# A change to a kernel

A Trainium2 kernel in raw Bass. Each change is traced through the code before it is run; then its result is given, and at the end why.

## The inputs

From the reference program:

~~~python
kernel_name = 'mk_early_fusion_d2_tok_img1024_r4_7502e7'
~~~

The reference program's inputs, by name, type and shape:

~~~text
x: float32 [32, 3, 224, 224]
txt: float32 [32, 77, 256]
L0_tok_W: float32 [768, 256]
L0_attn_Wq: float32 [1024, 256]
L0_attn_Wk: float32 [256, 256]
L0_attn_Wv: float32 [256, 256]
L0_attn_Wo: float32 [256, 1024]
L0_ffn_U1: float32 [256, 64]
L0_ffn_V1: float32 [64, 1024]
L0_ffn_b1: float32 [1024]
L0_ffn_U2: float32 [1024, 64]
L0_ffn_V2: float32 [64, 256]
L0_ffn_b2: float32 [256]
L1_attn_Wq: float32 [16, 256, 16]
L1_attn_Wk: float32 [16, 256, 16]
L1_attn_Wv: float32 [16, 256, 16]
L1_attn_gn_weight: float32 [256]
L1_attn_gn_bias: float32 [256]
L1_attn_Wout: float32 [256, 256]
L1_ffn_gate_w: float32 [256, 8]
L1_ffn_gate_b: float32 [8]
L1_ffn_expert_w: float32 [8, 256, 512]
L1_ffn_expert_b: float32 [8, 512]
L1_ffn_out_w: float32 [512, 256]
L1_ffn_out_b: float32 [256]
~~~

## The kernel

This version passes the check below. Parts that the changes do not touch are left out, as marked.

~~~python
import concourse.bass as bass
import numpy as np
from concourse import mybir
from contextlib import ExitStack
F32 = mybir.dt.float32
F32R = mybir.dt.float32r
U32 = mybir.dt.uint32
ALU = mybir.AluOpType
ACT = mybir.ActivationFunctionType
B, IMG_TOK, TXT_TOK, D = 32, 196, 77, 256
S = IMG_TOK + TXT_TOK
SP = S + 1
P = 128
CH = [(0, 128), (128, 128), (256, S - 256)]
PATCH_F = 768
FK = PATCH_F // P
NH, NKV, HD = 16, 4, 64
CAP = 30.0
D_FF, RANK = 1024, 64
MF = D_FF // P
RP = 8
NE, EH = 8, 512
# ... lines 23 to 26 left out
TW = S + 1 - 256
def build(nc, xT, txt, consts, w, out):
    ctx = ExitStack()
    with ctx:
        def sb(name, shape, dt=F32):
            return ctx.enter_context(nc.sbuf_tensor(name, shape, dt))
        def sem(name):
            return ctx.enter_context(nc.semaphore(name))
# ... lines 35 to 41 left out
        wq = halves("wq", [P, 2, NH * HD])
        wk = halves("wk", [P, 2, 2 * NKV * HD])
        wv = halves("wv", [P, 2, NKV * HD])
        wo = halves("wo", [P, 8, D])
        u1 = halves("u1", [P, 2, P])
        v1 = halves("v1", [P, D_FF])
        rwq = halves("rwq", [P, 2, D])
        rwk = halves("rwk", [P, 2, D])
# ... lines 50 to 57 left out
        wout = sb("wout", [P, 2, D])
# ... lines 59 to 65 left out
        tmask = sb("tmask", [CH[2][1], TW])
# ... lines 67 to 73 left out
        banks = ctx.enter_context(nc.psum_tensor("banks", [P, 8, 512], F32))
        psum = [banks[:, n, :] for n in range(8)]
        S_BANK, O_BANK, D_BANK, Y = psum[0:2], psum[2], psum[3], psum[4:8]
        QKV_BANK = [psum[0], psum[1], Y[0], Y[3]]
        def three(x, w):
            return ((x[0], w[0]), (x[0], w[1]), (x[1], w[0]))
        stage1 = ExitStack()
        with stage1:
            def sb1(name, shape, dt=F32):
                return stage1.enter_context(nc.sbuf_tensor(name, shape, dt))
# ... lines 84 to 119 left out
            def _(sp):
# ... lines 121 to 133 left out
            def _(pool):
# ... lines 135 to 148 left out
            def _(pe):
                pe.wait_ge(w_lo, 1)
                def embed(i, k, reuse):
# ... lines 152 to 156 left out
                    for t, (x, y, f) in enumerate(pairs):
                        mm = nc.tensor.matmul(psum[k][:, 0:D], x[:, k % 2, f, :], y[:, f, :], start=(t == 0), stop=(t == len(pairs) - 1))
# ... lines 159 to 166 left out
                for n in range(2 * NE):
# ... lines 168 to 171 left out
                    for t in range(4):
                        mm = nc.tensor.matmul(psum[n % 4][:, 0:D], ewT[:, e % 2, t, kd * P:(kd + 1) * P], ow[:, t, :],
                                              start=(t == 0), stop=(t == 3))
                    mm.then_inc(fuse_ps, 1)
                for t in range(4):
                    mm = nc.tensor.matmul(psum[4][0:NE, 0:D], ebT[:, t, :], ow[:, t, :], start=(t == 0), stop=(t == 3))
                mm.then_inc(fuse_ps, 1)
            @block.vector
            def _(dve):
# ... lines 181 to 215 left out
            def _(act):
# ... lines 217 to 256 left out
        with stage2:
            def sb2(name, shape, dt=F32):
                return stage2.enter_context(nc.sbuf_tensor(name, shape, dt))
            def sem2(name):
                return stage2.enter_context(nc.semaphore(name))
            h_in = sb2("h_in", [P, 3, D])
            h = sb2("h", [P, 3, D])
            h_out = sb2("h_out", [P, 3, D])
            st = {n: sb2(f"ln_st{n}", [P, 3, 6]) for n in (1, 2, 3)}
            mv = {n: sb2(f"ln_mv{n}", [P, 3, 2]) for n in (1, 2, 3)}
            ve = {n: sb2(f"ln_ve{n}", [P, 3]) for n in (1, 2, 3)}
            rs = {n: sb2(f"ln_rs{n}", [P, 3]) for n in (1, 2, 3)}
            xn = {n: sb2(f"xn{n}", [P, 3, D]) if n == 2 else h_in for n in (1, 2)}
            xt = {n: (sb2(f"xt_hi{n}", [P, 2, SP], F32R), sb2(f"xt_lo{n}", [P, 2, SP], F32R)) for n in (1, 2)}
            xn[3], xt[3] = xn[2], xt[2]
            qt = (sb2("qt_hi", [P, 8, SP], F32R), sb2("qt_lo", [P, 8, SP], F32R))
            kt = (sb2("kt_hi", [P, NKV, SP], F32R), sb2("kt_lo", [P, NKV, SP], F32R))
# ... lines 274 to 280 stand in the diff
            pt = sb2("pt", [P, SP], F32R)
            gelu = sb2("gelu", [P, MF, SP])
            qf = sb2("qf", [P, SP])
            rq = sb2("rq", [P, 2, 2, SP])
            rk = sb2("rk", [P, 2, SP])
            rkt = sb2("rkt", [P, 2, D])
            rv = sb2("rv", [P, 3, RP, 2, 32])
            state = sb2("state", [P, 4, P])
            rs_sb = [sb2("rs_sb", [P, 4, 2, 2, P]),
                     gelu[:, :, :].rearrange("p m t -> p (m t)")[:, 0:16 * P].rearrange("p (r m e q) -> p r m e q", r=4, m=2, e=2)]
            ct = sb2("ct", [P, 2, SP])
            gst = sb2("gst", [P, 2, 6])
            gmv = sb2("gmv", [P, 2, 2])
            gsq = sb2("gsq", [P, 2])
# ... lines 295 to 300 left out
            gms = sb2("gms", [P, 2])
            gbi = sb2("gbi", [P, 2])
            zeroed = sem2("zeroed")
            hin_in = sem2("hin_in")
            h_in_dma = sem2("h_in_dma")
            hout_dma = sem2("hout_dma")
            ln_mv = {n: sem2(f"ln_mv_done{n}") for n in (1, 2, 3)}
            ln_rs = {n: sem2(f"ln_rs_done{n}") for n in (1, 2, 3)}
            xn_done = {n: sem2(f"xn_done{n}") for n in (1, 2, 3)}
            xt_ps = {n: sem2(f"xt_ps{n}") for n in (1, 2, 3)}
            xt_act = {n: sem2(f"xt_act{n}") for n in (1, 2, 3)}
            xt_dve = {n: sem2(f"xt_dve{n}") for n in (1, 2, 3)}
            oproj_ps, att_added = sem2("oproj_ps"), sem2("att_added")
            qkv_ps, qk_hi, qk_lo, v_saved = (sem2(n) for n in ("qkv_ps", "qk_hi", "qk_lo", "v_saved"))
# ... lines 315 to 320 stand in the diff
            qf_ps, qf_saved = sem2("qf_ps"), sem2("qf_saved")
            b2_added, ffo_ps, ffn_added = sem2("b2_added"), sem2("ffo_ps"), sem2("ffn_added")
            rq_ps, rq_saved = sem2("rq_ps"), sem2("rq_saved")
            rk_ps, rk_saved = sem2("rk_ps"), sem2("rk_saved")
            rv_ps, rv_saved = sem2("rv_ps"), sem2("rv_saved")
            rkt_ps, rkt_saved = sem2("rkt_ps"), sem2("rkt_saved")
            state_ps, state_saved = sem2("state_ps"), sem2("state_saved")
            rs_ps, rs_masked = sem2("rs_ps"), sem2("rs_masked")
            rpv_ps, ct_saved = sem2("rpv_ps"), sem2("ct_saved")
            gn_ps, gn_dve, gn_pool, cn_done = sem2("gn_ps"), sem2("gn_dve"), sem2("gn_pool"), sem2("cn_done")
            wo_ps, ret_added = sem2("wo_ps"), sem2("ret_added")
            XT_BANK = {1: 6, 2: 4, 3: 5}
# ... lines 333 to 342 stand in the diff
            def turns(eng, turn):
                turn(0, False, True)
                turn(1, True, True)
# ... lines 346 to 350 left out
            def _(sp):
                def load(dst, n, s):
# ... lines 353 to 355 left out
                    sp.dma_start(dst[:, 0, :], h_img[bass.ds(r, P), :]).then_inc(s, 16)
                    sp.dma_start(dst[0:k, 1, :], h_img[bass.ds(r + P, k), :]).then_inc(s, 16)
                    sp.dma_start(dst[k:P, 1, :], txt[bass.ds(t, P - k), :]).then_inc(s, 16)
                    sp.dma_start(dst[0:CH[2][1], 2, :], txt[bass.ds(t + P - k, CH[2][1]), :]).then_inc(s, 16)
                def turn(i, prev, nxt):
# ... lines 361 to 368 left out
                    else:
                        sp.wait_ge(ret_added, 3 * (i - 1) + 3)
                        store(i - 1)
                def store(n):
                    sp.dma_start(h_ret[bass.ds(n * S, 2 * P), :].rearrange("(c p) d -> p c d", p=P), h_out[:, 0:2, :])\
                        .then_inc(hout_dma, 16)
                    sp.dma_start(h_ret[bass.ds(n * S + 2 * P, CH[2][1]), :], h_out[0:CH[2][1], 2, :]).then_inc(hout_dma, 16)
# ... lines 376 to 379 left out
            def _(pool):
                def ln_pow(n, e):
                    pool.wait_ge(ln_mv[n], 3 * e + 3)
                    nc.gpsimd.tensor_tensor(ve[n][:, :], mv[n][:, :, 1], eps[:, :], ALU.add).then_inc(ln_rs[n], 1)
                    pool.wait_ge(ln_rs[n], 2 * e + 1)
                    nc.gpsimd.tensor_tensor(rs[n][:, :], ve[n][:, :], half[:, :], ALU.pow).then_inc(ln_rs[n], 1)
# ... lines 386 to 402 stand in the diff
                            pool.wait_ge(xn_done[2], 3 * a + 3)
                            nc.gpsimd.tensor_tensor(h[:, 0:2, :], h[:, 0:2, :], b2[:, None, :].to_broadcast([P, 2, D]), ALU.add)\
                                .then_inc(b2_added, 1)
                            nc.gpsimd.tensor_tensor(h[0:CH[2][1], 2, :], h[0:CH[2][1], 2, :], b2[0:CH[2][1], :], ALU.add)\
                                .then_inc(b2_added, 1)
                        if hh == 3 and nxt:
# ... lines 409 to 421 stand in the diff
                        .then_inc(ot_lo, 1)
                pool.wait_ge(zeroed, ZEROED)
                ln_pow(1, 0)
                turns(pool, turn)
            @block.scalar
            def _(act):
                def ln_evac(n, e):
                    act.wait_ge(xt_ps[n], e + 1)
                    nc.scalar.activation(xt[n][0][:, :, 0:S], banks[:, XT_BANK[n]:XT_BANK[n] + 2, 0:S], ACT.Copy).then_inc(xt_act[n], 1)
# ... lines 431 to 449 stand in the diff
                            if hh >= 4:
                                act.wait_ge(pv_ps, NH * i + hh - 3)
                            nc.scalar.activation(probs[:, hh % 4, :], S_BANK[hh % 2][:, 0:420], ACT.Tanh,
# ... lines 453 to 479 stand in the diff
                        for m in range(4 * hh - 8, 4 * hh - 4):
# ... lines 481 to 489 stand in the diff
                                cp = nc.scalar.activation(
# ... lines 491 to 498 stand in the diff
                                             ACT.Copy).then_inc(ct_saved, 1)
                    if hh == 14:
                        act.wait_ge(gn_dve, 12 * a + 12)
                        for m in range(2):
                            nc.scalar.activation(ct[:, m, 0:S], ct[:, m, 0:S], ACT.Identity,
                                                 scale=gsc[:, m:m + 1], bias=gbi[:, m:m + 1]).then_inc(cn_done, 1)
                act.wait_ge(zeroed, ZEROED)
                ln_evac(1, 0)
                turns(act, turn)
            @block.vector
            def _(dve):
                for t in [x[:, :, S:SP].bitcast(F32) for n in (1, 2) for x in xt[n]] + [
                          rv[:, :, :, :, :], mv[1][:, :, :], mv[2][:, :, :], mv[3][:, :, :], ct[:, :, :]]:
                    nc.vector.memset(t, 0.0).then_inc(zeroed, 1)
                nc.vector.memset(v[:, :, :, :], 1.0).then_inc(zeroed, 1)
                def ln_stats(n, e, src):
# ... lines 515 to 517 left out
                    for c, (_, r) in enumerate(CH):
                        nc.vector.bn_aggr(mv[n][0:r, c, :], st[n][0:r, c, :]).then_inc(ln_mv[n], 1)
                def ln_apply(n, e, src):
                    dve.wait_ge(ln_rs[n], 2 * e + 2)
                    for c, (_, r) in enumerate(CH):
                        nc.vector.tensor_scalar(xn[n][0:r, c, :], src[0:r, c, :], mv[n][0:r, c, 0:1], rs[n][0:r, c:c + 1],
                                                ALU.subtract, ALU.mult).then_inc(xn_done[n], 1)
                def ln_evac(n, e):
                    dve.wait_ge(xt_act[n], e + 1)
                    nc.vector.tensor_tensor(xt[n][1][:, :, 0:S], banks[:, XT_BANK[n]:XT_BANK[n] + 2, 0:S],
                                            xt[n][0][:, :, 0:S].bitcast(F32), ALU.subtract).then_inc(xt_dve[n], 1)
# ... lines 529 to 588 stand in the diff
                                nc.vector.tensor_tensor(rq[:, m, e, :], RQ_BANK[m][:, 0:SP], dec_q[:, m, e, :], ALU.mult)\
                                    .then_inc(rq_saved, 1)
# ... lines 591 to 601 stand in the diff
                    for u in RS_AT.get(hh, ()):
                        dve.wait_ge(rs_ps, 9 * a + u + 1)
                        c = u // 4
                        n = CH[c][1]
                        if u == 8:
                            dve.wait_ge(rpv_ps, 3 * a + 1)
                            nc.vector.tensor_tensor(
                                rs_sb[0][0:n].rearrange("p r m e q -> p (r m e) q")[:, :, 0:n], RS_BANK(u)[0:n, 0:16 * n].rearrange("p (h q) -> p h q", q=n),
                                tri[0:n, None, 0:n].to_broadcast([n, NH, n]), ALU.mult).then_inc(rs_masked, 1)
                        else:
# ... lines 612 to 618 stand in the diff
                            nc.vector.bn_stats(gst[:, m, :], ct[:, m, 0:S]).then_inc(gn_dve, 1)
                        dve.drain()
                        for m in range(2):
                            nc.vector.bn_aggr(gmv[:, m, :], gst[:, m, :]).then_inc(gn_dve, 1)
                        dve.wait_ge(gn_dve, g + 4)
# ... lines 624 to 629 stand in the diff
                        nc.vector.tensor_tensor(gmm[:, :], gm[:, :, 0], gm[:, :, 0], ALU.mult).then_inc(gn_dve, 1)
                        dve.wait_ge(gn_dve, g + 8)
                        nc.vector.tensor_tensor(gvar[:, :], gm[:, :, 1], gmm[:, :], ALU.subtract).then_inc(gn_dve, 1)
                        dve.wait_ge(gn_pool, 2 * a + 2)
                        nc.vector.tensor_tensor(gsc[:, :], grs[:, :], gnw[:, :], ALU.mult).then_inc(gn_dve, 1)
                        dve.wait_ge(gn_dve, g + 10)
                        nc.vector.tensor_tensor(gms[:, :], gm[:, :, 0], gsc[:, :], ALU.mult).then_inc(gn_dve, 1)
                        dve.wait_ge(gn_dve, g + 11)
                        nc.vector.tensor_tensor(gbi[:, :], gnb[:, :], gms[:, :], ALU.subtract).then_inc(gn_dve, 1)
                    if hh == 15:
                        if not isinstance(a, int) or a > 0:
                            dve.wait_ge(hout_dma, 32 * a)
                        for c, (_, r) in enumerate(CH):
                            dve.wait_ge(wo_ps, 3 * a + c + 1)
                            nc.vector.tensor_tensor(h_out[0:r, c, :], Y[1 + c][0:r, 0:D], h[0:r, c, :], ALU.add).then_inc(ret_added, 1)
# ... lines 645 to 651 left out
            def _(pe):
                mm = nc.tensor.matmul
                def ln_transpose(n, e):
                    pe.wait_ge(xn_done[n], 3 * e + 3)
                    for k in range(2):
                        for c, (t, r) in enumerate(CH):
                            last = nc.tensor.transpose(psum[XT_BANK[n] + k][:, t:t + r], xn[n][0:r, c, k * P:(k + 1) * P], ident[0:r, 0:r])
                    last.then_inc(xt_ps[n], 1)
                def xt_ready(n, e):
                    pe.wait_ge(xt_dve[n], e + 1)
                def project(dst, pairs):
                    for t, (x, y) in enumerate(pairs):
                        last = mm(dst, x, y, start=(t == 0), stop=(t == len(pairs) - 1))
                    return last
                def features(dst, weight, cols, x):
                    return project(dst, [(w[:, k, cols[0]:cols[1]], y[:, k, :]) for k in range(2) for w, y in three(weight, x)])
                def tokens(dst, x, t, r, weight):
                    return project(dst, [(y[:, k, t:t + r], w[:, k, :]) for k in range(2) for y, w in three(x, weight)])
                def scores(i, hh):
                    g, j, s = hh // 4, hh // 2, 64 * (hh % 2)
                    if hh >= 2:
                        pe.wait_ge(cap_done, NH * i + hh - 1)
                    project(S_BANK[hh % 2][:, 0:SP], [(k[s:s + 64, g, 0:P], q[s:s + 64, j, :]) for k, q in three(kt, qt)])
                    project(S_BANK[hh % 2][:, SP:420], [(k[s:s + 64, g, P:2 * P], q[s:s + 64, j, P:SP]) for k, q in three(kt, qt)])\
                        .then_inc(score_ps, 1)
                def weighted(i, hh):
                    g, odd = hh // 4, hh % 2
# ... lines 679 to 685 stand in the diff
                        right = (probs[:, hh % 4, 0:SP], probs[:, hh % 4, SP:420], tail_p[:, hh % 2, hh // 2, :])[c]
                        last = mm(psum[2 + odd][:, t:SP], left, right, start=(c == 0), stop=(c == 2))
                    last.then_inc(pv_ps, 1)
                def turn(i, prev, nxt):
# ... lines 690 to 719 stand in the diff
                            last = project(psum[2 + hh % 2][0:r, hh // 2 * TW:(hh // 2 + 1) * TW],
# ... lines 721 to 763 stand in the diff
                            else:
                                pe.wait_ge(rk_saved, 2 * a + 1)
                            tokens(RV_BANK[c][0:r, 0:D], xt[3], t, r, rwv).then_inc(rv_ps, 1)
                        for c in range(2):
                            if c == 0:
                                pe.wait_ge(rk_saved, 2 * a + 2)
                            else:
# ... lines 771 to 777 stand in the diff
                            for m in range(2):
                                n = 2 * c + m
                                last = mm(Y[0][:, n * P:(n + 1) * P], rkt[:, c, m * P:(m + 1) * P], heads_of(c, m), start=True, stop=True)
                        last.then_inc(state_ps, 1)
                    for u in RS_AT.get(hh, ()):
# ... lines 783 to 787 left out
                        t, r = CH[c]
                        pairs = [pr + 4 * m for pr in range(4) for m in range(2)] if u == 8 else (u % 4, u % 4 + 4)
                        for n, pr in enumerate(pairs):
                            m, q = pr // 4, 32 * (pr % 4)
                            if n in (2, 4, 6):
                                pe.drain()
# ... lines 794 to 821 stand in the diff
                        pe.wait_ge(state_saved, a + 1)
                    else:
                        pe.wait_ge(ct_saved, 3 * a + c)
                    pe.wait_ge(rs_masked, 9 * a + (4, 8, 9)[c])
                    for m in range(2):
                        o = m * D
                        for cc in range(c):
                            for e in range(2):
                                mm(Y[0][:, o:o + r], state[:, 2 * cc + m, :], rq[:, m, e, t:t + r],
                                   start=(cc == 0 and e == 0), stop=False, skip_group_check=True)
                        for q in range(4):
                            pr = 4 * m + q
                            for e in range(2):
                                last = mm(Y[0][32 * q:32 * q + 32, o:o + r], rv[0:r, c, pr, e, :], rs_sb[c % 2][0:r, q, m, e, 0:r],
                                          start=(c == 0 and e == 0), stop=(e == 1), skip_group_check=True)
                    last.then_inc(rpv_ps, 1)
# ... lines 838 to 841 left out
        with stage3:
            def sb3(name, shape, dt=F32):
                return stage3.enter_context(nc.sbuf_tensor(name, shape, dt))
            def sem3(name):
                return stage3.enter_context(nc.semaphore(name))
# ... lines 847 to 871 left out
            XB, LB, HB, BB, EBK = psum[0], psum[1], psum[2], psum[3], psum[4:8]
# ... lines 873 to 875 left out
            def _(sp):
# ... lines 877 to 889 left out
            def _(pool):
# ... lines 891 to 900 left out
            def _(act):
# ... lines 902 to 923 left out
            def _(dve):
# ... lines 925 to 929 left out
                def normalise(n, k, r):
                    dve.wait_ge(e_rs, 2 * n + 2)
                    nc.vector.tensor_scalar(exn[0:r, k, :], eh[0:r, k, :], emv[0:r, k, 0:1], ers[0:r, k:k + 1],
                                            ALU.subtract, ALU.mult).then_inc(e_xn, 1)
# ... lines 934 to 988 left out
            def _(pe):
                mm = nc.tensor.matmul
                def turn_x(n, k, r):
                    pe.wait_ge(e_xn, n + 1)
                    for kk in range(2):
                        last = nc.tensor.transpose(XB[:, kk * P:kk * P + r], exn[0:r, k, kk * P:(kk + 1) * P], ident[0:r, 0:r])
                    last.then_inc(ext_ps, 1)
                def logits(n, k, r):
# ... lines 997 to 999 left out
                    for t, (x, g, kk) in enumerate(terms):
                        last = mm(LB[0:r, 0:NE], x[:, k, kk, 0:r], g[:, kk, :], start=(t == 0), stop=(t == 7))
# ... lines 1002 to 1049 left out
        "wq": tiles(g["L0_attn_Wq"].T), "wk": tiles(np.concatenate([wkT, wkT], 2).reshape(D, 2 * NKV * HD)),
        "wv": tiles(g["L0_attn_Wv"].T), "wo": tiles(g["L0_attn_Wo"].T),
# ... lines 1052 to 1054 left out
        "rwq": tiles(heads(g["L1_attn_Wq"])), "rwk": tiles(heads(g["L1_attn_Wk"])), "rwv": tiles(heads(g["L1_attn_Wv"])),
        "gnw": g["L1_attn_gn_weight"].reshape(2, P).T, "gnb": g["L1_attn_gn_bias"].reshape(2, P).T,
        "wout": tiles(g["L1_attn_Wout"]), "gate_w": tiles(g["L1_ffn_gate_w"]),
# ... lines 1058 to 1094 left out
~~~

## The check

Each version is built for the chip and then run in the instruction-level simulator with its race detector on. The run must end, and the outputs must be finite and agree with the reference within bounds. A version can fail by a data race, a semaphore race, a deadlock, NaN or inf, wrong values, a read of memory that it has not written, or a refusal by the build. The simulator fills memory that was never written with NaN and refuses most reads of bytes that still belong to an earlier tile. The race detector takes semaphore waits and drains, with what follows from them, as order. Queue order serves between TensorE's matmuls and transposes, except in the row-tile case below; on another engine it does not order a compute instruction's write after an earlier compute instruction's read, whatever the distance. It also counts as data races, when nothing orders them, two engines on one PSUM bank and 32-partition quadrant, reads included; two matmuls from different row tiles of one tiling mode into one bank and quadrant; and two Pool instructions in which different Q7 cores both read or both write the same 16 partitions, the cores being counted from each operand's start partition. A wait on an engine's compute instruction covers its earlier compute instructions. Most reads of SBUF or PSUM bytes last written under another tensor's name are refused, padding included.

## Change 1, to the kernel above

~~~diff
--- before.py
+++ after.py
@@ -274,7 +274,7 @@
             v = sb2("v", [P, 3, 2 * NKV + 1, HD])
             probs = sb2("probs", [P, 4, 420])
             tail_p = sb2("tail_p", [CH[2][1], 2, NH // 2, TW])
-            den = sb2("den", [P, SP])
+            den = sb2("den", [P, 2, SP])
             ot_f = sb2("ot_f", [P, 2, SP])
             ot = (sb2("ot_hi", [P, 8, SP], F32R), sb2("ot_lo", [P, 8, SP], F32R))
             pt_hi = sb2("pt_hi", [P, SP], F32R)
@@ -315,6 +315,7 @@
             tail_ps, tail_act, tail_done = sem2("tail_ps"), sem2("tail_act"), sem2("tail_done")
             score_ps, cap_done, exp_done, prob_done = (sem2(n) for n in ("score_ps", "cap_done", "exp_done", "prob_done"))
             pv_ps, den_saved, inv_done = sem2("pv_ps"), sem2("den_saved"), sem2("inv_done")
+            pv_saved = sem2("pv_saved")
             ot_done, ot_hi, ot_lo = sem2("ot_done"), sem2("ot_hi_done"), sem2("ot_lo_done")
             p_ps, p_hi, p_saved = sem2("p_ps"), sem2("p_hi"), sem2("p_saved")
             ff_ps, gelu_done = sem2("ff_ps"), sem2("gelu_done")
@@ -333,10 +334,10 @@
             RV_BANK = (Y[3], Y[0], Y[1])
             def qkv_bank(u):
                 return QKV_BANK[u % 4]
-            OP_BANK = (Y[1], Y[2], Y[0])
+            OP_BANK = (Y[1][:, 0:D], Y[2][:, 0:D], Y[2][:, D:2 * D])
             ZEROED = 10
             RQ_BANK, RK_BANK, RKT_BANK = (Y[3], Y[0]), (Y[1], Y[2]), (Y[2], Y[3])
-            RS_AT = {9: (0, 1), 10: (2, 3), 11: (4, 5), 12: (6, 7, 8)}
+            RS_AT = {8: (0, 1), 9: (2, 3), 10: (4, 5), 11: (6, 7, 8)}
             def RS_BANK(u):
                 return Y[1 + u % 3]
             block = stage2.enter_context(nc.Block())
@@ -386,17 +387,19 @@
                 def turn(i, prev, nxt):
                     a = i - 1
                     if prev:
+                        attention_lo(a, 7)
                         ln_pow(2, a)
-                    if nxt is not None:
-                        pool.wait_ge(tail_act, 2 * i + 2)
-                        nc.gpsimd.tensor_tensor(tail_p[:, :, :, :].rearrange("p e h q -> p (e h) q"),
-                                                tail_p[:, :, :, :].rearrange("p e h q -> p (e h) q"),
-                                                tmask[:, None, :].to_broadcast([CH[2][1], NH, TW]), ALU.mult).then_inc(tail_done, 1)
                     for hh in range(NH):
                         if nxt is not None:
                             pool.wait_ge(exp_done, NH * i + hh + 1)
                             nc.gpsimd.tensor_tensor(probs[:, hh % 4, 0:W0], probs[:, hh % 4, 0:W0], pmask[:, :], ALU.mult)\
                                 .then_inc(prob_done, 1)
+                            if hh == 0:
+                                pool.wait_ge(tail_act, 2 * i + 2)
+                                nc.gpsimd.tensor_tensor(tail_p[:, :, :, :].rearrange("p e h q -> p (e h) q"),
+                                                        tail_p[:, :, :, :].rearrange("p e h q -> p (e h) q"),
+                                                        tmask[:, None, :].to_broadcast([CH[2][1], NH, TW]), ALU.mult)\
+                                    .then_inc(tail_done, 1)
                             if hh % 2 and hh >= 3:
                                 attention_lo(i, hh // 2 - 1)
                         if hh == 1 and prev:
@@ -409,13 +412,11 @@
                             ln_pow(1, i + 1)
                         if hh == 5 and prev:
                             ln_pow(3, a)
-                        if hh == 14 and prev:
+                        if hh == 13 and prev:
                             pool.wait_ge(gn_dve, 12 * a + 9)
                             nc.gpsimd.tensor_tensor(gve[:, :], gvar[:, :], eps[:, 0:2], ALU.add).then_inc(gn_pool, 1)
                             pool.wait_ge(gn_pool, 2 * a + 1)
                             nc.gpsimd.tensor_tensor(grs[:, :], gve[:, :], half[:, 0:2], ALU.pow).then_inc(gn_pool, 1)
-                    if nxt is not None:
-                        attention_lo(i, 7)
                 def attention_lo(i, j):
                     pool.wait_ge(ot_hi, 8 * i + j + 1)
                     nc.gpsimd.tensor_tensor(ot[1][:, j, :], ot_f[:, j % 2, :], ot[0][:, j, :].bitcast(F32), ALU.subtract)\
@@ -431,19 +432,19 @@
                 def turn(i, prev, nxt):
                     a = i - 1
                     if nxt is not None:
-                        for u in range(12):
+                        for u in range(15):
                             act.wait_ge(qkv_ps, 15 * i + u + 1)
-                            dst = qt[0][:, u, :] if u < 8 else kt[0][:, u - 8, :]
-                            nc.scalar.activation(dst, qkv_bank(u)[:, 0:SP], ACT.Copy).then_inc(qk_hi, 1)
-                        for c, (_, r) in enumerate(CH):
-                            act.wait_ge(qkv_ps, 15 * i + 13 + c)
-                            nc.scalar.activation(v[0:r, c, 1::2, :], qkv_bank(12 + c)[0:r, 0:NKV * HD].rearrange("p (g d) -> p g d", g=NKV),
-                                                 ACT.Copy).then_inc(v_saved, 1)
-                        act.wait_ge(tail_ps, i + 1)
-                        nc.scalar.activation(tail_p[:, :, :, :], banks[0:CH[2][1], 2:4, 0:NH // 2 * TW].rearrange("p e (h q) -> p e h q", q=TW),
-                                             ACT.Tanh, scale=HD ** -0.5 / CAP).then_inc(tail_act, 1)
-                        act.wait_ge(tail_act, 2 * i + 1)
-                        nc.scalar.activation(tail_p[:, :, :, :], tail_p[:, :, :, :], ACT.Exp, scale=CAP).then_inc(tail_act, 1)
+                            if 8 <= u < 11:
+                                r = CH[u - 8][1]
+                                nc.scalar.activation(v[0:r, u - 8, 1::2, :], qkv_bank(u)[0:r, 0:NKV * HD].rearrange("p (g d) -> p g d", g=NKV),
+                                                     ACT.Copy).then_inc(v_saved, 1)
+                            else:
+                                dst = qt[0][:, u, :] if u < 8 else kt[0][:, u - 11, :]
+                                nc.scalar.activation(dst, qkv_bank(u)[:, 0:SP], ACT.Copy).then_inc(qk_hi, 1)
+                            if u == 3 and prev:
+                                attention_hi(a, 7)
+                    else:
+                        attention_hi(a, 7)
                     for hh in range(NH):
                         if nxt is not None:
                             act.wait_ge(score_ps, NH * i + hh + 1)
@@ -453,27 +454,37 @@
                                                  scale=HD ** -0.5 / CAP).then_inc(cap_done, 1)
                             act.wait_ge(cap_done, NH * i + hh + 1)
                             nc.scalar.activation(probs[:, hh % 4, :], probs[:, hh % 4, :], ACT.Exp, scale=CAP).then_inc(exp_done, 1)
-                            if hh % 2 == 0 and hh:
-                                denominators(i, hh // 2 - 1)
+                            if hh == 0:
+                                act.wait_ge(tail_ps, i + 1)
+                                nc.scalar.activation(tail_p[:, :, :, :], banks[0:CH[2][1], 2:4, 0:NH // 2 * TW].rearrange("p e (h q) -> p e h q", q=TW),
+                                                     ACT.Tanh, scale=HD ** -0.5 / CAP).then_inc(tail_act, 1)
+                                act.wait_ge(tail_act, 2 * i + 1)
+                                nc.scalar.activation(tail_p[:, :, :, :], tail_p[:, :, :, :], ACT.Exp, scale=CAP).then_inc(tail_act, 1)
+                            elif hh % 2 == 0:
+                                pair_out(i, hh // 2 - 1)
                             if hh % 2 and hh >= 3:
                                 attention_hi(i, hh // 2 - 1)
                         if prev:
                             rest(hh, a)
-                        if hh == 6 and nxt:
+                        if hh == 5 and nxt:
                             ln_evac(1, i + 1)
                     if nxt is not None:
-                        denominators(i, 7)
-                        attention_hi(i, 7)
-                def denominators(i, j):
+                        pair_out(i, 7)
+                def pair_out(i, j):
                     act.wait_ge(pv_ps, NH * i + 2 * j + 2)
-                    nc.scalar.activation(den[0:64, :], O_BANK[64:128, 0:SP], ACT.Copy)
-                    nc.scalar.activation(den[64:128, :], D_BANK[0:64, 0:SP], ACT.Copy).then_inc(den_saved, 1)
+                    if j >= 2 or not isinstance(i, int) or i > 0:
+                        act.wait_ge(ot_lo, 8 * i + j - 1)
+                    nc.scalar.activation(den[0:64, j % 2, :], O_BANK[64:128, 0:SP], ACT.Copy)
+                    nc.scalar.activation(den[64:128, j % 2, :], D_BANK[0:64, 0:SP], ACT.Copy).then_inc(den_saved, 1)
+                    nc.scalar.activation(ot_f[0:64, j % 2, :], O_BANK[0:64, 0:SP], ACT.Copy)
+                    nc.scalar.activation(ot_f[64:128, j % 2, :], D_BANK[64:128, 0:SP], ACT.Copy).then_inc(pv_saved, 1)
                 def attention_hi(i, j):
                     act.wait_ge(ot_done, 8 * i + j + 1)
                     nc.scalar.activation(ot[0][:, j, :], ot_f[:, j % 2, :], ACT.Copy).then_inc(ot_hi, 1)
                 def rest(hh, a):
+                    if hh == 0:
+                        ln_evac(2, a)
                     if hh == 1:
-                        ln_evac(2, a)
                         act.wait_ge(p_ps, a + 1)
                         nc.scalar.activation(pt_hi[:, :], Y[2][:, 0:SP], ACT.Copy).then_inc(p_hi, 1)
                     if hh in (2, 3):
@@ -481,9 +492,9 @@
                             act.wait_ge(ff_ps, MF * a + m + 1)
                             nc.scalar.activation(gelu[:, m, :], Y[(3 + m) % 4][:, 0:SP], ACT.Gelu_apprx_tanh,
                                                  bias=b1[:, m:m + 1]).then_inc(gelu_done, 1)
+                    if hh == 6:
+                        ln_evac(3, a)
                     if hh == 7:
-                        ln_evac(3, a)
-                    if hh == 8:
                         for c, (_, n) in enumerate(CH):
                             act.wait_ge(rv_ps, 3 * a + c + 1)
                             for e in range(2):
@@ -491,8 +502,8 @@
                                     rv[0:n, c, :, e, 16 * e:16 * e + 16],
                                     RV_BANK[c][0:n, 0:D].rearrange("p (r e d) -> p r e d", e=2, d=16)[:, :, e, :], ACT.Copy)
                             cp.then_inc(rv_saved, 1)
-                    if hh in (11, 12, 13):
-                        c = hh - 11
+                    if hh in (10, 11, 12):
+                        c = hh - 10
                         t, n = CH[c]
                         act.wait_ge(rpv_ps, 3 * a + c + 1)
                         nc.scalar.activation(ct[:, :, t:t + n], Y[0][:, :].rearrange("p (m q) -> p m q", m=2)[:, :, 0:n],
@@ -529,60 +540,70 @@
                 def turn(i, prev, nxt):
                     a = i - 1
                     if nxt is not None:
-                        for u in range(12):
+                        for u in range(8):
                             dve.wait_ge(qk_hi, 12 * i + u + 1)
-                            n, t = (u, qt) if u < 8 else (u - 8, kt)
-                            nc.vector.tensor_tensor(t[1][:, n, :], qkv_bank(u)[:, 0:SP], t[0][:, n, :].bitcast(F32), ALU.subtract)\
+                            nc.vector.tensor_tensor(qt[1][:, u, :], qkv_bank(u)[:, 0:SP], qt[0][:, u, :].bitcast(F32), ALU.subtract)\
                                 .then_inc(qk_lo, 1)
                     if prev:
                         dve.wait_ge(h_in_dma, 64 * a + 64)
                         for c, (_, r) in enumerate(CH):
                             dve.wait_ge(oproj_ps, 3 * a + c + 1)
-                            nc.vector.tensor_tensor(h[0:r, c, :], OP_BANK[c][0:r, 0:D], h[0:r, c, :], ALU.add).then_inc(att_added, 1)
+                            nc.vector.tensor_tensor(h[0:r, c, :], OP_BANK[c][0:r, :], h[0:r, c, :], ALU.add).then_inc(att_added, 1)
                         dve.wait_ge(att_added, 3 * a + 3)
                         ln_stats(2, a, h)
+                    if nxt is not None:
+                        for u in range(4):
+                            dve.wait_ge(qk_hi, 12 * i + u + 9)
+                            nc.vector.tensor_tensor(kt[1][:, u, :], qkv_bank(11 + u)[:, 0:SP], kt[0][:, u, :].bitcast(F32), ALU.subtract)\
+                                .then_inc(qk_lo, 1)
+                    if prev:
                         ln_apply(2, a, h)
                     for hh in range(NH):
                         if prev:
-                            rest(hh, a)
+                            rest_first(hh, a)
+                        if nxt is not None and hh % 2 == 0 and hh:
+                            normalise(i, hh // 2 - 1)
                         if nxt:
                             if hh == 3:
                                 dve.wait_ge(hin_in, 64 * (i + 1) + 64)
                                 ln_stats(1, i + 1, h_in)
                             if hh == 4:
                                 ln_apply(1, i + 1, h_in)
-                            if hh == 6:
+                            if hh == 5:
                                 ln_evac(1, i + 1)
-                        if nxt is not None and hh % 2:
-                            j = hh // 2
-                            dve.wait_ge(den_saved, 8 * i + j + 1)
-                            nc.vector.reciprocal(den[:, :], den[:, :]).then_inc(inv_done, 1)
-                            if j >= 2:
-                                dve.wait_ge(ot_lo, 8 * i + j - 1)
-                            dve.wait_ge(inv_done, 8 * i + j + 1)
-                            nc.vector.tensor_tensor(ot_f[0:64, j % 2, :], O_BANK[0:64, 0:SP], den[0:64, :], ALU.mult)
-                            nc.vector.tensor_tensor(ot_f[64:128, j % 2, :], D_BANK[64:128, 0:SP], den[64:128, :], ALU.mult)\
-                                .then_inc(ot_done, 1)
+                        if prev:
+                            rest(hh, a)
+                    if nxt is not None:
+                        normalise(i, 7)
+                def normalise(i, j):
+                    dve.wait_ge(den_saved, 8 * i + j + 1)
+                    nc.vector.reciprocal(den[:, j % 2, :], den[:, j % 2, :]).then_inc(inv_done, 1)
+                    dve.wait_ge(pv_saved, 8 * i + j + 1)
+                    dve.wait_ge(inv_done, 8 * i + j + 1)
+                    nc.vector.tensor_tensor(ot_f[:, j % 2, :], ot_f[:, j % 2, :], den[:, j % 2, :], ALU.mult).then_inc(ot_done, 1)
+                def rest_first(hh, a):
+                    if hh == 0:
+                        ln_evac(2, a)
+                    if hh == 4:
+                        dve.wait_ge(qf_ps, a + 1)
+                        nc.vector.tensor_copy(qf[:, :], Y[3][:, 0:SP]).then_inc(qf_saved, 1)
+                    if hh == 6:
+                        ln_evac(3, a)
                 def rest(hh, a):
                     if hh == 1:
-                        ln_evac(2, a)
                         dve.wait_ge(p_hi, a + 1)
                         nc.vector.scalar_tensor_tensor(out=pt[:, :], in0=pt_hi[:, :].bitcast(F32), scalar=lower[:, 0:1],
                                                        in1=Y[2][:, 0:SP], op0=ALU.mult, op1=ALU.add).then_inc(p_saved, 1)
                     if hh == 4:
-                        dve.wait_ge(qf_ps, a + 1)
-                        nc.vector.tensor_copy(qf[:, :], Y[3][:, 0:SP]).then_inc(qf_saved, 1)
-                    if hh == 5:
                         dve.wait_ge(b2_added, 2 * a + 2)
                         for c, (_, r) in enumerate(CH):
                             dve.wait_ge(ffo_ps, 3 * a + c + 1)
                             nc.vector.tensor_tensor(h[0:r, c, :], Y[c][0:r, 0:D], h[0:r, c, :], ALU.add).then_inc(ffn_added, 1)
                         dve.wait_ge(ffn_added, 3 * a + 3)
                         ln_stats(3, a, h)
-                    if hh == 6:
+                    if hh == 5:
                         ln_apply(3, a, h)
                     if hh == 7:
-                        ln_evac(3, a)
                         for m in range(2):
                             dve.wait_ge(rq_ps, 2 * a + m + 1)
                             for e in range(2):
@@ -591,11 +612,10 @@
                         for m in range(2):
                             dve.wait_ge(rk_ps, 2 * a + m + 1)
                             nc.vector.tensor_tensor(rk[:, m, :], RK_BANK[m][:, 0:SP], dec_k[:, m, :], ALU.mult).then_inc(rk_saved, 1)
-                    if hh == 8:
                         for c in range(2):
                             dve.wait_ge(rkt_ps, 2 * a + c + 1)
                             nc.vector.tensor_tensor(rkt[:, c, :], RKT_BANK[c][:, 0:D], dec_kt[:, c, :], ALU.mult).then_inc(rkt_saved, 1)
-                    if hh == 9:
+                    if hh == 8:
                         dve.wait_ge(state_ps, a + 1)
                         nc.vector.tensor_tensor(state[:, :, :], Y[0][:, :].rearrange("p (n q) -> p n q", n=4),
                                                 blockdiag[:, None, :].to_broadcast([P, 4, P]), ALU.mult).then_inc(state_saved, 1)
@@ -612,7 +632,7 @@
                             nc.vector.tensor_tensor(
                                 rs_sb[c][:, u % 4, :, :, :], RS_BANK(u)[:, :].rearrange("p (m e q) -> p m e q", m=2, e=2),
                                 tri[:, None, None, :].to_broadcast([P, 2, 2, P]), ALU.mult).then_inc(rs_masked, 1)
-                    if hh == 14:
+                    if hh == 12:
                         g = 12 * a
                         dve.wait_ge(ct_saved, 3 * a + 3)
                         for m in range(2):
@@ -624,6 +644,8 @@
                         nc.vector.tensor_tensor(gsq[:, :], gmv[:, :, 0], gmv[:, :, 0], ALU.mult).then_inc(gn_dve, 1)
                         dve.wait_ge(gn_dve, g + 5)
                         nc.vector.tensor_tensor(gmv[:, :, 1], gsq[:, :], gmv[:, :, 1], ALU.add).then_inc(gn_dve, 1)
+                    if hh == 13:
+                        g = 12 * a
                         dve.wait_ge(gn_ps, a + 1)
                         nc.vector.tensor_copy(gm[:, :, :], Y[0][:, 0:4].rearrange("p (m s) -> p m s", m=2)).then_inc(gn_dve, 1)
                         dve.wait_ge(gn_dve, g + 7)
@@ -679,7 +701,7 @@
                     if hh == 0:
                         pe.wait_ge(tail_done, i + 1)
                     elif not odd:
-                        pe.wait_ge(ot_done, 8 * i + hh // 2)
+                        pe.wait_ge(pv_saved, 8 * i + hh // 2)
                     pe.wait_ge(prob_done, NH * i + hh + 1)
                     for c, (t, r) in enumerate(CH):
                         left = v[0:r, c, 2 * g + 1 - odd:2 * g + 3 - odd, :]
@@ -690,30 +712,21 @@
                     a = i - 1
                     if nxt is not None:
                         xt_ready(1, i)
-                        for u in range(15):
-                            if u >= 4:
-                                pe.wait_ge(qk_lo, 12 * i + u - 3)
-                            if u == 2 and (not isinstance(i, int) or i > 1):
-                                pe.wait_ge(ret_added, 3 * a)
-                            if u < 8:
-                                last = features(qkv_bank(u)[:, 0:SP], wq, (u * P, (u + 1) * P), xt[1])
-                            elif u < 12:
-                                last = features(qkv_bank(u)[:, 0:SP], wk, ((u - 8) * P, (u - 7) * P), xt[1])
-                            else:
-                                t, r = CH[u - 12]
-                                last = tokens(qkv_bank(u)[0:r, 0:NKV * HD], xt[1], t, r, wv)
-                            last.then_inc(qkv_ps, 1)
-                        pe.wait_ge(qk_lo, 12 * i + 12)
-                        pe.wait_ge(v_saved, 3 * i + 3)
+                        for u in range(8):
+                            unit(i, u, a)
                     if prev:
                         pe.wait_ge(ot_lo, 8 * a + 8)
                         if nxt is None:
                             pe.wait_ge(ret_added, 3 * a)
                         for c, (t, r) in enumerate(CH):
-                            project(OP_BANK[c][0:r, 0:D], [(o[:, j, t:t + r], w[:, j, :]) for j in range(8) for o, w in three(ot, wo)])\
+                            project(OP_BANK[c][0:r, :], [(o[:, j, t:t + r], w[:, j, :]) for j in range(8) for o, w in three(ot, wo)])\
                                 .then_inc(oproj_ps, 1)
                     if nxt is not None:
+                        for u in range(8, 15):
+                            unit(i, u, a)
+                        pe.wait_ge(qk_lo, 12 * i + 10)
                         scores(i, 0)
+                        pe.wait_ge(qk_lo, 12 * i + 12)
                         t, r = CH[2]
                         for hh in range(NH):
                             s = 64 * (hh % 2)
@@ -721,43 +734,76 @@
                                            [(k[s:s + 64, hh // 4, t:t + r], q[s:s + 64, hh // 2, t:SP]) for k, q in three(kt, qt)])
                         last.then_inc(tail_ps, 1)
                     for hh in range(NH):
+                        if prev:
+                            before(hh, a, nxt)
+                        if hh == 5 and nxt:
+                            if prev:
+                                pe.wait_ge(ffn_added, 3 * a + 3)
+                            ln_transpose(1, i + 1)
                         if nxt is not None and hh < NH - 1:
                             scores(i, hh + 1)
                         if prev:
                             rest(hh, a)
-                        if hh == 6 and nxt:
-                            if prev:
-                                pe.wait_ge(ffn_added, 3 * a + 3)
-                            ln_transpose(1, i + 1)
-                        if hh == 7 and prev:
-                            if nxt:
-                                xt_ready(1, i + 1)
-                            retention_in(a)
                         if nxt is not None:
                             weighted(i, hh)
-                def rest(hh, a):
-                    if hh == 1:
+                        if prev:
+                            after(hh, a)
+                def unit(i, u, a):
+                    if 4 <= u < 12:
+                        pe.wait_ge(qk_lo, 12 * i + u - 3)
+                    elif u >= 12:
+                        pe.wait_ge(v_saved, 3 * i + u - 11)
+                    if u == 2 and (not isinstance(i, int) or i > 1):
+                        pe.wait_ge(ret_added, 3 * a)
+                    if u < 8:
+                        last = features(qkv_bank(u)[:, 0:SP], wq, (u * P, (u + 1) * P), xt[1])
+                    elif u < 11:
+                        t, r = CH[u - 8]
+                        last = tokens(qkv_bank(u)[0:r, 0:NKV * HD], xt[1], t, r, wv)
+                    else:
+                        last = features(qkv_bank(u)[:, 0:SP], wk, ((u - 11) * P, (u - 10) * P), xt[1])
+                    last.then_inc(qkv_ps, 1)
+                def before(hh, a, nxt):
+                    if hh == 0:
                         ln_transpose(2, a)
+                    if hh == 6:
+                        if nxt:
+                            xt_ready(1, a + 2)
+                        ln_transpose(3, a)
+                def after(hh, a):
+                    if hh == 0:
                         xt_ready(2, a)
                         features(Y[2][:, 0:SP], u1, (0, P), xt[2]).then_inc(p_ps, 1)
-                    if hh in (2, 3):
-                        if hh == 2:
-                            pe.wait_ge(p_saved, a + 1)
-                        for m in range(4 * hh - 8, 4 * hh - 4):
-                            if m >= 4:
-                                pe.wait_ge(gelu_done, MF * a + m - 3)
-                            project(Y[(3 + m) % 4][:, 0:SP], [(w[:, m * P:(m + 1) * P], pt[:, :]) for w in v1]).then_inc(ff_ps, 1)
-                    if hh == 4:
+                    if hh == 3:
                         pe.wait_ge(gelu_done, MF * a + MF)
                         for m in range(MF):
                             s = 64 * (m % 2)
                             last = mm(Y[3][s:s + 64, 0:SP], u2[:, m, :], gelu[:, m, :], start=(m < 2), stop=(m >= MF - 2))
                         last.then_inc(qf_ps, 1)
-                    if hh == 5:
+                    if hh == 6:
+                        xt_ready(3, a)
+                        for bank, weight, s in ((RQ_BANK, rwq, rq_ps), (RK_BANK, rwk, rk_ps)):
+                            for m in range(2):
+                                features(bank[m][:, 0:SP], weight, (m * P, (m + 1) * P), xt[3]).then_inc(s, 1)
+                    if hh == 14:
+                        pe.wait_ge(cn_done, 2 * a + 2)
+                        for c, (t, r) in enumerate(CH):
+                            for m in range(2):
+                                last = mm(Y[1 + c][0:r, 0:D], ct[:, m, t:t + r], wout[:, m, :], start=(m == 0), stop=(m == 1))
+                            last.then_inc(wo_ps, 1)
+                def rest(hh, a):
+                    if hh in (1, 2):
+                        if hh == 1:
+                            pe.wait_ge(p_saved, a + 1)
+                        for m in range(4 * hh - 4, 4 * hh):
+                            if m >= 4:
+                                pe.wait_ge(gelu_done, MF * a + m - 3)
+                            project(Y[(3 + m) % 4][:, 0:SP], [(w[:, m * P:(m + 1) * P], pt[:, :]) for w in v1]).then_inc(ff_ps, 1)
+                    if hh == 4:
                         pe.wait_ge(qf_saved, a + 1)
                         for c, (t, r) in enumerate(CH):
                             mm(Y[c][0:r, 0:D], qf[:, t:t + r], v2[:, :], start=True, stop=True).then_inc(ffo_ps, 1)
-                    if hh == 8:
+                    if hh == 7:
                         for c, (t, r) in enumerate(CH):
                             if c < 2:
                                 pe.wait_ge(rq_saved, 4 * a + 2 * c + 2)
@@ -771,7 +817,7 @@
                                 pe.wait_ge(rv_saved, 3 * a + 1)
                             t, r = CH[c]
                             tokens(RKT_BANK[c][0:r, 0:D], xt[3], t, r, rwk).then_inc(rkt_ps, 1)
-                    if hh == 9:
+                    if hh == 8:
                         pe.wait_ge(rkt_saved, 2 * a + 2)
                         pe.wait_ge(rv_saved, 3 * a + 3)
                         for c in range(2):
@@ -794,28 +840,16 @@
                             last = mm(RS_BANK(u)[0:r, 2 * r * n:2 * r * (n + 1)].rearrange("p (e q) -> p e q", e=2),
                                       rk[q:q + 32, m, t:t + r], rq[q:q + 32, m, :, t:t + r], start=True, stop=True)
                         last.then_inc(rs_ps, 1)
-                    if hh in (11, 12, 13):
-                        retained(hh - 11, a)
-                    if hh == 14:
+                    if hh in (10, 11, 12):
+                        retained(hh - 10, a)
+                    if hh == 13:
                         pe.wait_ge(ct_saved, 3 * a + 3)
                         pe.wait_ge(gn_dve, 12 * a + 6)
                         mm(Y[0][:, 0:4], headavg[:, :], gmv[:, :, :].rearrange("p m s -> p (m s)"), start=True, stop=True)\
                             .then_inc(gn_ps, 1)
-                    if hh == 15:
-                        pe.wait_ge(cn_done, 2 * a + 2)
-                        for c, (t, r) in enumerate(CH):
-                            for m in range(2):
-                                last = mm(Y[1 + c][0:r, 0:D], ct[:, m, t:t + r], wout[:, m, :], start=(m == 0), stop=(m == 1))
-                            last.then_inc(wo_ps, 1)
                 def heads_of(c, m):
                     full = rv[:, c, 4 * m:4 * m + 4, :, :].rearrange("p r e d -> p r (e d)")
                     return bass.AP(full.tensor, full.offset, [list(full.ap[0]), [64, 4], [48, 2], [1, 16]])
-                def retention_in(a):
-                    ln_transpose(3, a)
-                    xt_ready(3, a)
-                    for bank, weight, s in ((RQ_BANK, rwq, rq_ps), (RK_BANK, rwk, rk_ps)):
-                        for m in range(2):
-                            features(bank[m][:, 0:SP], weight, (m * P, (m + 1) * P), xt[3]).then_inc(s, 1)
                 def retained(c, a):
                     t, r = CH[c]
                     if c == 0:
~~~

### Trace

1. Hunks in order.
- `den` becomes [P,2,SP]; new semaphore `pv_saved`.
- `OP_BANK` becomes Y[1] columns 0:256, Y[2] 0:256, Y[2] 256:512; `RS_AT` moves one head earlier.
- Pool: `attention_lo(.,7)` moves to the next turn's start, the tail mask goes inside hh 0, the gn ops go to hh 13.
- ScalarE: unit order q(0-7), v(8-10), k(11-14); `attention_hi(a,7)` after u 3; tail tanh at hh 0; `pair_out` copies `den` and `ot_f`; `rest` moves earlier.
- VectorE: q and k low halves split around the `h` adds; `normalise` works in SBUF; `rest_first`.
- TensorE: `unit`, o-projection between u 7 and u 8, `before`/`rest`/`after`; `weighted` waits on `pv_saved`.

Banks: `QKV_BANK` = 0, 1, 4, 7; Y[0..3] = 4..7; xt2 in 4-5, xt3 in 5-6, xt1 in 6-7.

2. Units, turn i. `qk_hi` counts q as 1..8 and k as 9..12. u 4..11 wait `qk_lo >= 12i+u-3`, the low half of unit u-4 (q) on the same bank. u 12..14 wait `v_saved` 1..3, the copies of units 8..10. k units 11..14 sit on banks 7, 0, 1, 4. `scores(i,0)` writes bank 0 after `qk_lo 12i+10` (k1, bank 0) and reads group 0. `qk_lo 12i+12` frees bank 1 before `scores(i,1)`. `v_saved` 3 precedes u 14, so `weighted` sees `v`. The ring holds.

3. Does the o-projection stall? It waits `ot_lo 8a+8`. Pool's `attention_lo(a,7)` needs `ot_hi 8a+8`, which ScalarE gives after u 3, and that needs `ot_done 8a+8` from `normalise(a,7)` at the end of VectorE's previous turn. VectorE's adds wait `oproj_ps` before the k low halves; u 8..14 need only `qk_lo <= 12i+8` and `v_saved`. No cycle.

4. O-projection banks 5 and 6. Earlier readers: the `h_out` adds, covered by `ret_added 3a` at u 2. Chunks 1 and 2 now share bank 6. TensorE increments `oproj_ps` after chunk 1 and issues chunk 2's 24 matmuls into bank 6, columns 256:512, partitions 0:17, with no wait. VectorE, after `dve.wait_ge(oproj_ps, 3 * a + c + 1)` with c=1, reads `OP_BANK[1][0:128, :]`, bank 6, all quadrants. Does anything hold that read until chunk 2 ends? Its earlier waits are `qk_hi 12i+8` (unit 7, before the projection), `h_in_dma`, and `oproj_ps` 3a+1 and 3a+2. `h_in_dma` is raised by SP's load for turn a, in lines left out; the `h` adds are what follow it, and no printed line ties it to `oproj_ps 3a+3`. Chunk 2 does not wait on `att_added` either. With a=0: the c=1 read needs `oproj_ps >= 2`, and chunk 2 ends at 3. TensorE writes and VectorE reads bank 6, quadrant 0, unordered. The Trainium skill's page "PSUM — Partial Sum Buffer" states that two engines on one bank and quadrant collide even at disjoint columns, and the check counts this as a data race. Before the change chunk 2 went to Y[0], a different bank. Fault at turn 1.

5. `ln_transpose(2,a)` at `before(0)` writes banks 4-5. `xn_done[2]` follows, on VectorE, the k3 low read of bank 4 and the adds from bank 5. ScalarE's k3 read is covered through `qk_hi`. `p` into bank 6 follows `xt_ready(2)`. Ordered.

6. Tail matmuls write banks 2-3. The last readers are now ScalarE's `pair_out(a,7)` copies, which precede the turn-i q copies; TensorE waited on `qk_lo`, which follows `qk_hi`. `weighted(i,0)` waits `tail_done`, after `tail_act 2i+2`. The tail tanh overwrites `tail_p`, last read by turn a's `weighted`; `pair_out(a,7)` waited `pv_ps 16a+16`. Pool order: `prob_done` 1, then the tail mask. Closed.

7. `pair_out(i,j)`. j=2, i=0 waits `ot_lo >= 1`, pair 0's Pool read of `ot_f` slot 0. That follows `ot_hi`, `ot_done` and thus VectorE's reads of `den` slot 0. j=0, i=1 waits `ot_lo >= 7` (pair 6); j=1 waits 8 (pair 7). At hh 4 ScalarE needs `attention_lo(i,0)`, at Pool's hh 3, after `exp_done` 4 and `ot_hi` 1 from ScalarE's hh 3. That needs `normalise(i,0)` at VectorE's hh 2, after `pair_out(i,0)` at ScalarE's hh 2. `weighted(i,2)` waits `pv_saved` 1, given after the exp of head 2; `scores(2)` was issued at hh 1. Live. `normalise` waits `den_saved`, `pv_saved` and `inv_done` before its in-place multiply.

8. `ot[0][:,7]` is written in turn i for pair (a,7); its earlier reader was the projection of turn a, before the `pv_ps` waits. Slots 0..6 are written after `pv_ps` of turn i, after the projection. Ordered.

9. FFN. At hh 1, m 0..3 write banks 7, 4, 5, 6 after `p_saved`, which covers bank 6 and the xt2 reads. At hh 2, m=4 waits `gelu_done` 1 from ScalarE's `rest(2)`, which follows head 2's exp (scores issued at hh 1) and `pair_out(i,0)` (`pv_ps` 2 from hh 1). At `after(3)`, `gelu_done` 8 is reachable. At hh 4 TensorE waits `qf_saved`; VectorE's `rest_first(4)` comes first. `ln_transpose(1)` on banks 6-7 waits `ffn_added 3a+3`, after `normalise(i,1)`, whose `pv_ps` 4 came at hh 3.

10. `before(6)` waits `xt_ready(1,a+2)`, that is `xt_dve[1] >= i+2`, then writes banks 5-6. `after(6)` writes 7, 4, 5, 6 after `xt_ready(3)`. At hh 7, `rq_saved` comes from VectorE's `rest(7)`, after `normalise(i,2)`, which needs `pv_ps` 6. `rv_saved 3a+1` comes from ScalarE's `rest(7)`, after `attention_hi(i,2)`. No cycle appears. The waits ahead of the `RS_AT` matmuls are left out.

11. Group norm. VectorE's hh 12 needs `ct_saved` 3 from ScalarE's `rest(12)`; TensorE's hh 13 waits `gn_dve` 6; Pool's hh 13 waits 9; VectorE waits `gn_pool` in `rest(13)`, and Pool's prior `attention_lo(i,5)` needs `normalise(i,5)` from hh 12. `after(14)` waits `cn_done`, given after `pair_out(i,6)`, whose `ot_lo` 6... value is 8i+5 (pair 4), met at Pool's hh 11. Consistent.

12. `den` grows by 274×4 = 1096 bytes a partition; the total cannot be formed from the printed lines.

13. The one fault found is step 4: the c=1 add and chunk 2's matmuls share bank 6, quadrant 0, with no semaphore between them on any schedule. The moved waits give no deadlock in the printed lines. The forecast is a data race at turn 1.

Verdict before the run: it fails with a data race (chance of passing: 9 in 100).

### Result

The version failed with a data race.

~~~text
PsumBankConflict: PSUM bank conflict (core 0): DVE READ(banks) and the earlier PE WRITE(banks) both use PSUM bank 6, partitions 0-31, and nothing orders them: the earlier instruction is PE instruction #1360 and engine DVE is only synchronized with PE instructions through #1340.
Prior Instruction I-3848 :  PE Matmult out=[dt.float32@banks_set+3328:[[4096, 17], [1, 256]]] in=[dt.float32r@wo_lo_set+1536:[[2048, 128], [1, 256]], dt.float32r@ot_hi_set+1900:[[2192, 128], [1, 17]]] start_tensor_calc=False stop_tensor_calc=False tile_size=(128, 32) tile_position=(0, 0) 
Current Instruction I-2618 : DVE TensorTensor wait:S[oproj_ps]>=2 out=[dt.float32@h_set+256:[[768, 128], [1, 256]]] in=[dt.float32@banks_set+3072:[[4096, 128], [1, 256]], dt.float32@h_set+256:[[768, 128], [1, 256]]] op=AluOpType.add  update:S[att_added]++1
~~~

## Trying a fix

Step 4 found this fault. In the message, DVE's add of chunk 1 (columns from 3072, after `oproj_ps` >= 2 with a=0) meets PE #1360, chunk 2's matmul at 3328 on 17 partitions, both in bank 6; DVE knows PE only through #1340. The add must wait for chunk 2's increment, 3a+3.

~~~diff
--- before.py
+++ after.py
@@ -548,5 +548,5 @@
                         dve.wait_ge(h_in_dma, 64 * a + 64)
                         for c, (_, r) in enumerate(CH):
-                            dve.wait_ge(oproj_ps, 3 * a + c + 1)
+                            dve.wait_ge(oproj_ps, 3 * a + (1, 3, 3)[c])
                             nc.vector.tensor_tensor(h[0:r, c, :], OP_BANK[c][0:r, :], h[0:r, c, :], ALU.add).then_inc(att_added, 1)
                         dve.wait_ge(att_added, 3 * a + 3)
~~~

With c=1 the add waits for all three projection chunks, so no TensorE write to bank 6 is open when VectorE reads it. Chunk 2's start comes after chunk 1's sum is complete and clears bits, not data. TensorE issues chunk 2 without waiting for `att_added`, so no cycle arises, and no space is added. What remains is a second fault later in the reordered heads, perhaps at a wait in the left-out lines; the printed ones appear closed. Chance of passing: 85 in 100.

The patched version passed the check.

The run confirms that this wait closes the conflict and that no second fault hid behind it in the simulator; the patched version was not run on a chip. The patch cures the fault. It gives up the overlap of chunk 1's add with chunk 2's matmuls. "must wait" is too strict: TensorE could instead wait for the add of chunk 1 (`att_added` >= 3a+2) before it issues chunk 2, or `OP_BANK` could put chunk 2 in a bank ordered against its other users.

## Why change 1 failed

The rule stands in the message and in the Trainium skill's page "PSUM — Partial Sum Buffer": two engines on one bank and 32-partition quadrant need an order. The per-chunk wait was enough in the passing kernel, because `(Y[1], Y[2], Y[0])` gave each chunk its own bank.

By that page a chip raises `PSUM_COLLISION` and mostly returns wrong read data when the accesses overlap, which is likely here (not run).

The trace in hindsight. Step 4 decided it, with the right pair, bank, quadrant and turn. Step 7 is false in "At hh 4 ScalarE needs `attention_lo(i,0)`": hh 4 runs `pair_out(i,1)`, which waits `ot_lo >= 8i` (no wait for i=0). The wait for 8i+1 belongs to `pair_out(i,2)` at hh 6. The liveness finding is unaffected.

Step 4 rested on left-out lines for `h_in_dma`; the message settles that doubt. Step 10 left the waits before the `RS_AT` matmuls open, and the patched version passed with them unchanged. Step 12 could not form the SBUF total; the build was accepted, so the space fits.

To carry over. When a change packs two matmul outputs into different columns of one PSUM bank, check every quadrant they share. Where another engine reads the first output, either that read waits for the last matmul of the second output, or the second output's first matmul waits for the read. A wait on the first output's own increment gives neither order.
